# A change to a kernel

A Trainium2 kernel in raw Bass. Each change is traced through the code before it is run; then its result is given, and at the end why.

## The inputs

From the reference program:

~~~python
kernel_name = 'mk_sandwich_d1_jaxref_r8_7fdab2'
_drawn_inputs = setup_inputs
def setup_inputs(seed: int=0):
    np.random.seed(seed)
    _w = jnp.asarray
    def _L0_attn_setup():
        import jax, jax.numpy as jnp
        import numpy as np
        B, T, C, R = (8, 128, 128, 64)
        EPS = 1e-05
        key = jax.random.key(seed)
        ks = jax.random.split(key, 8)
        x = jax.random.normal(ks[0], (B, T, C), dtype=jnp.float32)
        W_attn = jax.random.normal(ks[1], (3 * C, C), dtype=jnp.float32) * 0.02
        W_proj = jax.random.normal(ks[2], (C, C), dtype=jnp.float32) * 0.02
        lora_attn_A = jax.random.normal(ks[3], (C, R), dtype=jnp.float32) * 0.02
        lora_attn_B = jax.random.normal(ks[4], (R, 3 * C), dtype=jnp.float32) * 0.02
        lora_proj_A = jax.random.normal(ks[5], (C, R), dtype=jnp.float32) * 0.02
        lora_proj_B = jax.random.normal(ks[6], (R, C), dtype=jnp.float32) * 0.02
        bn_gamma = jnp.ones((3 * C,), dtype=jnp.float32)
        bn_beta = jnp.zeros((3 * C,), dtype=jnp.float32)
        return {'x': x, 'W_attn': W_attn, 'W_proj': W_proj, 'lora_attn_A': lora_attn_A, 'lora_attn_B': lora_attn_B, 'lora_proj_A': lora_proj_A, 'lora_proj_B': lora_proj_B, 'bn_gamma': bn_gamma, 'bn_beta': bn_beta}
    _L0_attn_in = _L0_attn_setup()
    def _L0_ffn_setup():
        import jax, jax.numpy as jnp
        import numpy as np
        E = 16
        F_C = 2.0
        D = 128
        I = 4 * D
        IS = 2 * D
        B, S = (4, 128)
        key = jax.random.key(seed)
        ks = jax.random.split(key, 8)
        w = 0.02
        return {'hidden_states': jax.random.normal(ks[0], (B, S, D), dtype=jnp.float32), 'gate_w': jax.random.normal(ks[1], (E, D), dtype=jnp.float32) * w, 'Wg': jax.random.normal(ks[2], (E, I, D), dtype=jnp.float32) * w, 'Wu': jax.random.normal(ks[3], (E, I, D), dtype=jnp.float32) * w, 'Wd': jax.random.normal(ks[4], (E, D, I), dtype=jnp.float32) * w, 'Sg': jax.random.normal(ks[5], (IS, D), dtype=jnp.float32) * w, 'Su': jax.random.normal(ks[6], (IS, D), dtype=jnp.float32) * w, 'Sd': jax.random.normal(ks[7], (D, IS), dtype=jnp.float32) * w}
    _L0_ffn_in = _L0_ffn_setup()
    _d = {'L0_attn_x': _L0_attn_in['x'], 'L0_attn_W_attn': _L0_attn_in['W_attn'], 'L0_attn_W_proj': _L0_attn_in['W_proj'], 'L0_attn_lora_attn_A': _L0_attn_in['lora_attn_A'], 'L0_attn_lora_attn_B': _L0_attn_in['lora_attn_B'], 'L0_attn_lora_proj_A': _L0_attn_in['lora_proj_A'], 'L0_attn_lora_proj_B': _L0_attn_in['lora_proj_B'], 'L0_attn_bn_gamma': _L0_attn_in['bn_gamma'], 'L0_attn_bn_beta': _L0_attn_in['bn_beta'], 'L0_ffn_gate_w': _L0_ffn_in['gate_w'], 'L0_ffn_Wg': _L0_ffn_in['Wg'], 'L0_ffn_Wu': _L0_ffn_in['Wu'], 'L0_ffn_Wd': _L0_ffn_in['Wd'], 'L0_ffn_Sg': _L0_ffn_in['Sg'], 'L0_ffn_Su': _L0_ffn_in['Su'], 'L0_ffn_Sd': _L0_ffn_in['Sd']}
    _x0 = _d['L0_attn_x']
    _d['L0_attn_x'] = jax.random.normal(jax.random.fold_in(jax.random.key(seed), 1), (16, 256, 128), dtype=_x0.dtype)
    del _x0
    return _d
def setup_inputs(seed=0):
    import zlib
    import numpy as np
    out = dict(_drawn_inputs(seed))
    spreads = {'L0_attn_bn_gamma': (1.0, 0.2), 'L0_attn_bn_beta': (0.0, 0.1)}
    factors = {}
    for name, (base, spread) in spreads.items():
        noise = np.random.default_rng([zlib.crc32(name.encode()), seed]).standard_normal(out[name].shape)
        drawn = base * np.exp(spread * noise) if base else spread * noise
        out[name] = jnp.asarray(drawn.astype(out[name].dtype))
    for name, factor in factors.items():
        out[name] = (out[name] * factor).astype(out[name].dtype)
    return out
~~~

## The kernel

This version passes the check below. Parts that the changes do not touch are left out, as marked.

~~~python
from contextlib import ExitStack
import concourse.bass as bass
from concourse import mybir
F32 = mybir.dt.float32
BF16 = mybir.dt.bfloat16
F16 = mybir.dt.float16
I32 = mybir.dt.int32
ALU = mybir.AluOpType
ACT = mybir.ActivationFunctionType
AX = mybir.AxisListType.X
P = 128
EPS = 1e-5
MASKED = -1.0e30
ds = bass.ds
def pipeline(eng, body, steps, lo, hi, turn=2):
    for n in range(lo):
        body(n // turn, n % turn)
    with eng.Fori(lo // turn, hi // turn) as h:
        for k in range(turn):
            body(h, k)
    for n in range(hi, steps):
        body(n // turn, n % turn)
def stage(h, k, behind, count, turn=2):
    n = turn * h + k - behind
    if isinstance(n, int) and not 0 <= n < count:
        return None
    return n, h + (k - behind) // turn, (k - behind) % turn
# ... lines 28 to 53 stand in the diff
        def sb(name, shape, dt=F32):
            return ctx.enter_context(nc.sbuf_tensor(name, shape, dt))
        def sem(name):
            return ctx.enter_context(nc.semaphore(name))
        bank = [ctx.enter_context(nc.psum_tensor(f"bank{i}", [P, 512], F32)) for i in range(8)]
        x_sb = sb("x_sb", [P, NT, D])
        xT = sb("xT", [P, TOK])
        ident = sb("ident", [P, P])
        ident16 = sb("ident16", [P, P], BF16)
        causal = sb("causal", [P, 384], BF16)
        ones16 = sb("ones16", [P, P], BF16)
        before = sb("before", [P, P], BF16)
        differ = sb("differ", [P, P], F16)
        shift = sb("shift", [P, P], F16)
        same_expert = sb("same_expert", [P, P])
        neg_half = sb("neg_half", [P, 4])
# ... lines 70 to 87 stand in the diff
        wmp = sb("wmp", [P, D])
        wmpT = sb("wmpT", [P, D])
# ... lines 90 to 95 left out
        mix = sb("mix", [P, D])
        mix_bias = sb("mix_bias", [P, 1])
# ... lines 98 to 108 left out
        vals = sb("vals", [P, 2, 256])
        zT = sb("zT", [P, 2, 256])
        top = sb("top", [P, 2, 2])
        nbias = sb("nbias", [P, 2, 2])
        probs = sb("probs", [P, 2, 384])
# ... lines 114 to 119 left out
        veps2 = sb("veps2", [P, 2, 4])
        rstd2 = sb("rstd2", [P, 2, 4])
# ... lines 122 to 128 stand in the diff
        rinv = sb("rinv", [P, NT])
# ... lines 130 to 139 stand in the diff
        above = sb("above", [P, E, 32])
# ... lines 141 to 149 left out
        started = sb("started", [P, 2, CAP], F16)
# ... lines 151 to 160 stand in the diff
        sout = sb("sout", [P, 2, 4, D])
# ... lines 162 to 172 left out
        attn_loaded = sem("attn_loaded")
        ffn_loaded = sem("ffn_loaded")
# ... lines 175 to 194 left out
        z_done = sem("z_done")
        z_copied = sem("z_copied")
        scores_done = sem("scores_done")
        max_step = sem("max_step")
        exp_done = sem("exp_done")
        rsums_done = sem("rsums_done")
        probs_turned = sem("probs_turned")
        probsT_ready = sem("probsT_ready")
        xT_now_loaded = [sem(f"xT_now_loaded{i}") for i in range(2)]
        vals_done = sem("vals_done")
        vals_copied = sem("vals_copied")
        f_done = sem("f_done")
# ... lines 207 to 213 left out
        shift_ready = sem("shift_ready")
        xr_ready = sem("xr_ready")
        xr_stored = [sem(f"xr_stored{i}") for i in range(2)]
        xr_turned = sem("xr_turned")
        xrT_ready = sem("xrT_ready")
        xrT_kept = [sem(f"xrT_kept{i}") for i in range(2)]
        logits_done = sem("logits_done")
# ... lines 221 to 226 left out
        counted = sem("counted")
        counts_summed = sem("counts_summed")
        search_step = sem("search_step")
# ... lines 230 to 237 left out
        rank_dve = sem("rank_dve")
# ... lines 239 to 245 left out
        idx_step = sem("idx_step")
        gathered = [sem(f"gathered{i}") for i in range(2)]
# ... lines 248 to 256 left out
        eo_scaled = sem("eo_scaled")
        scattered = [sem(f"scattered{i}") for i in range(2)]
# ... lines 259 to 264 left out
        fin_ready_pool = sem("fin_ready_pool")
# ... lines 266 to 272 stand in the diff
        acc_v = acc.rearrange("(t q) d -> q t d", q=P)
        table_v = table.rearrange("(t q) r -> q t r", q=P)
        acc_sb = xT[:, :].rearrange("p (t d) -> p t d", d=D)
        block = ctx.enter_context(nc.Block())
        @block.sync
        def _(sp):
# ... lines 279 to 286 left out
            def load_now(n, k):
                need(sp, vals_done, n - 1)
                sp.dma_start(xT_now[:, k, :], xT[:, ds(256 * n, 256)]).then_inc(xT_now_loaded[k], 16)
            def body(h, k):
                if s := stage(h, k, -1, B):
                    load_now(s[0], s[2])
                if s := stage(h, k, 4, B):
# ... lines 294 to 299 stand in the diff
            load_now(0, 0)
            pipeline(sp, body, A_STEPS, A_LO, A_HI)
# ... lines 302 to 340 left out
        def _(pool):
            done = [0]
            def step(ins):
                done[0] += 1
                ins.then_inc(consts_step, 1)
                pool.wait_ge(consts_step, done[0])
# ... lines 347 to 369 left out
            step(nc.gpsimd.affine_select(out=before[:, :], in_=ones16[:, :], compare_op=ALU.is_gt, fill=0.0, base=0,
                                         pattern=[[1, P]], channel_multiplier=-1))
            step(nc.gpsimd.memset(shift[:], 0.0))
            step(diagonal(shift[:, :], 1.0, 1))
            step(nc.gpsimd.memset(differ[:], 0.0))
            step(diagonal(differ[:, :], 1.0, 0))
            step(diagonal(differ[:, :], -1.0, 1))
# ... lines 377 to 388 stand in the diff
            def body(h, k):
                if s := stage(h, k, 2, B + 2):
                    n, _, kk = s
# ... lines 392 to 404 left out
            def gather(s):
                n, _, k4 = s
                k = k4 % 2
                pool.wait_ge(score_stored, 16)
                pool.wait_ge(idx_step, PER_IDX * (n + 1))
                need(pool, xg_turned, n - 1)
                need(pool, kept, n - 1)
                pool.sem_inc(pool_waited, 1)
# ... lines 413 to 425 stand in the diff
                    pool.wait_ge(scattered[0], 16 * NS * (pair + 1))
# ... lines 427 to 433 stand in the diff
                    gather(s)
                if s := stage(h, k, 1, E, E_TURN):
                    scatter(s)
            for b in range(2):
                pool.wait_ge(xr_stored[b], 16 * (B // 2))
# ... lines 439 to 441 left out
            def last(h, k):
# ... lines 443 to 448 left out
                if s := stage(h, k, 1, NG):
# ... lines 450 to 452 left out
                    nc.gpsimd.tensor_tensor(x_sb[:, t, :], x_sb[:, t, :], acc_sb[:, t, :],
                                            ALU.add).then_inc(fin_ready_pool, 1)
            pipeline(pool, last, NG + 1, 2, NG)
        @block.tensor
# ... lines 457 to 463 stand in the diff
                nc.tensor.matmul(bank[4][:, 0:D], pat[:, :], pb[:, :], start=False, stop=True).then_inc(prep_pe, 1)
                pe.wait_ge(prep_act, 2)
                for j in range(3):
                    last = nc.tensor.transpose(bank[5][:, j * P:(j + 1) * P], wm_raw[:, j * D:(j + 1) * D], ident[:, :])
                last.then_inc(prep_pe, 1)
                nc.tensor.transpose(bank[6][:, 0:P], wmp[:, :], ident[:, :]).then_inc(prep_pe, 1)
# ... lines 470 to 499 left out
            for j in range(3):
                last = nc.tensor.matmul(bank[5][:, j:j + 1], wgram[:, j * D:(j + 1) * D], ones[:, 0:1],
# ... lines 502 to 507 left out
            nc.tensor.matmul(bank[5][:, 0:D], wns[:, 2, :], p2T[:, :], start=True, stop=True)
# ... lines 509 to 530 stand in the diff
                    pe.wait_ge(vals_copied, n + 1)
                    need(pe, f_ready, 2 * n)
                    nc.tensor.matmul(bank[5][:, 0:P], probsT[:, kk, 0:P], vals[:, kk, 0:P], start=True, stop=True)
                    nc.tensor.matmul(bank[5][:, P:256], probsT[:, kk, P:256], vals[:, kk, 0:P],
                                     start=True, stop=False)
# ... lines 536 to 570 stand in the diff
                last = nc.tensor.transpose(bank[0][:, a * P:(a + 1) * P],
                                           score[:, 8 * a:8 * a + 8, :].rearrange("p t e -> p (t e)"), ident[:, :])
            last.then_inc(score_turned, 1)
            for b in range(2):
                pe.wait_ge(xrT_kept[b], 16 * (B // 2))
            pe.wait_ge(consts_ready, 2)
            def shared(h, k):
                s0, s1 = stage(h, k, 0, NG), stage(h, k, 1, NG)
                def out_half(a):
                    if s1:
                        g, _, kk = s1
# ... lines 582 to 584 left out
                        for j in range(2 * a, 2 * a + 2):
                            for c in range(SC):
                                last = nc.tensor.matmul(bank[5][:, j * D:(j + 1) * D],
                                                        shid[:, kk, c, j * P:(j + 1) * P], sd[:, c, :],
# ... lines 589 to 598 stand in the diff
                        g = s0[0]
                        cols = ds(512 * g, 512)
# ... lines 601 to 614 stand in the diff
            pe.wait_ge(rank_dve, 8)
# ... lines 616 to 618 left out
            pe.wait_ge(rank_dve, 14)
# ... lines 620 to 655 left out
            def down(s):
                n, h, k4 = s
# ... lines 658 to 664 stand in the diff
                                                w_down[:, k, c * P:(c + 1) * P], start=c == 0, stop=c == IC - 1)
                last.then_inc(eo_done, 1)
# ... lines 667 to 684 left out
            turn_tokens((0, 0, 0))
# ... lines 686 to 698 stand in the diff
                nc.scalar.activation(wmp[:, :], bank[4][:, 0:D], ACT.Copy).then_inc(prep_act, 1)
                act.wait_ge(prep_pe, 4)
                nc.scalar.activation(wmT[:, :].rearrange("p (r k) -> p k r", k=3),
                                     bank[5][:, 0:384].rearrange("p (k r) -> p k r", k=3), ACT.Copy).then_inc(prep_act, 1)
                nc.scalar.activation(wmpT[:, :], bank[6][:, 0:P], ACT.Copy).then_inc(prep_act, 1)
# ... lines 704 to 707 left out
            def first_norm(h, k):
                if s := stage(h, k, 0, NG):
# ... lines 710 to 712 left out
                    for i in range(2, 4):
                        nc.scalar.activation(xn[:, kk, i, 0:D], x_sb[:, ds(4 * g + i, 1), :].rearrange("p a d -> p (a d)"),
                                             ACT.Identity, bias=shiftm[:, kk, i:i + 1],
                                             scale=rstd[:, kk, i:i + 1]).then_inc(ln1_done_act, 1)
                if s := stage(h, k, 1, NG):
                    g, _, kk = s
                    act.wait_ge(ln1_turned, g + 1)
                    nc.scalar.activation(xT[:, ds(512 * g, 512)], bank[kk][:, :], ACT.Copy).then_inc(xT_ready, 1)
                    if isinstance(g, int) and g == 1:
# ... lines 722 to 756 stand in the diff
                    nc.scalar.activation(xrT[:, kk, :], bank[6][:, 0:256], ACT.Copy).then_inc(xrT_ready, 1)
                if s0:
                    n, _, kk = s0
                    act.wait_ge(max_step, PER_MAX * (n + 1))
                    need(act, probs_turned, n - 1)
                    need(act, rsums_done, n - 1)
                    for j, (lo, hi) in enumerate(((0, P), (P, 384))):
# ... lines 764 to 769 stand in the diff
            act.wait_ge(score_turned, 1)
            nc.scalar.activation(by_expert[:, :], bank[0][:, :], ACT.Copy).then_inc(by_expert_ready, 1)
            def shared(h, k):
# ... lines 773 to 826 left out
        def _(dve):
# ... lines 828 to 893 left out
            nc.vector.tensor_reduce(outw_mean[:, :], outw_raw[:, :, :], AX, ALU.add).then_inc(fold_mean, 1)
            dve.wait_ge(fold_mean, 1)
            nc.vector.scalar_tensor_tensor(out=outw[:, :, :], in0=outw_mean[:, :].unsqueeze(2).to_broadcast([P, 2, D]),
                                           scalar=-1.0 / D, in1=outw_raw[:, :, :],
# ... lines 898 to 903 stand in the diff
                    need(dve, xr_ready, n - 1)
                    nc.vector.scalar_tensor_tensor(out=shift2[:, kk, :], in0=mv2[:, 1 - kk, 2:4, 0], scalar=-1.0,
                                                   in1=rstd2[:, 1 - kk, 2:4], op0=ALU.mult,
                                                   op1=ALU.mult).then_inc(shift_ready, 1)
                if s := stage(h, k, 3, B):
                    n, _, kk = s
# ... lines 910 to 932 left out
                if s := stage(h, k, 2, B + 2):
                    n, _, kk = s
# ... lines 935 to 939 left out
                    for j in range(4):
# ... lines 941 to 954 stand in the diff
            nc.vector.tensor_reduce(rmax[:, :], lg, AX, ALU.max).then_inc(soft_dve, 1)
# ... lines 956 to 959 left out
            nc.vector.tensor_reduce(rsum[:, :], logit[:, :, :], AX, ALU.add).then_inc(soft_dve, 1)
            dve.wait_ge(soft_dve, 3)
            nc.vector.reciprocal(rinv[:, :], rsum[:, :]).then_inc(soft_dve, 1)
            dve.wait_ge(soft_dve, 4)
# ... lines 964 to 999 stand in the diff
                dve.wait_ge(chunks_loaded, 16)
                ch = chunked[:, :, :].rearrange("p j e -> p e j")
                lw = least[:, :].unsqueeze(2).to_broadcast([P, E, 32])
                nc.vector.tensor_tensor(above[:, :, :], ch, lw, ALU.is_gt).then_inc(rank_dve, 1)
                nc.vector.tensor_tensor(equal[:, :, :], ch, lw, ALU.is_equal).then_inc(rank_dve, 1)
# ... lines 1005 to 1039 left out
            def index(s):
                n, h, k4 = s
                dve.wait_ge(looked_up, n + 1)
                lk = bank[0][:, 0:NS * 33].rearrange("p (t j) -> p t j", j=33)
                nc.vector.tensor_tensor(passed[:, :, :], lk[:, :, 0:32], slot_col[:, :, :], ALU.is_le).then_inc(idx_step, 1)
                dve.wait_ge(idx_step, PER_IDX * n + 1)
                nc.vector.tensor_reduce(passed_sum[:, :], passed[:, :, :], AX, ALU.add).then_inc(idx_step, 1)
                dve.wait_ge(idx_step, PER_IDX * n + 2)
# ... lines 1048 to 1059 stand in the diff
                n, _, k4 = s
                k = k4 % 2
# ... lines 1062 to 1073 left out
            def scale_out(s):
                n, h, k4 = s
                k = k4 % 2
# ... lines 1077 to 1082 stand in the diff
            def experts(h, k):
                this, following = stage(h, k, 0, E, E_TURN), stage(h, k, -1, E, E_TURN)
                later = stage(h, k, -3, E, E_TURN)
                def hidden(c):
                    if this:
                        n, _, kk = this
# ... lines 1089 to 1155 left out
def kernel(**inputs):
# ... lines 1157 to 1159 left out
    a = {k: np.asarray(v) for k, v in inputs.items()}
    x = a["L0_attn_x"]
# ... lines 1162 to 1182 stand in the diff
    args = {k: nc.dram_tensor(f"in_{k}", v.shape, mybir.dt.from_np(v.dtype), kind="ExternalInput").ap()
# ... lines 1184 to 1188 left out
~~~

## The check

Each version is built for the chip and then run in the instruction-level simulator with its race detector on. The run must end, and the outputs must be finite and agree with the reference within bounds. A version can fail by a data race, a semaphore race, a deadlock, NaN or inf, wrong values, a read of memory that it has not written, or a refusal by the build. The simulator fills memory that was never written with NaN and refuses most reads of bytes that still belong to an earlier tile.

## Change 1, to the kernel above

~~~diff
--- before.py
+++ after.py
@@ -28,26 +28,27 @@
 def need(eng, semaphore, value):
     if not isinstance(value, int) or value > 0:
         eng.wait_ge(semaphore, value)
-def build(nc, x, w_attn, w_proj, attn_a_t, attn_b, proj_a_t, proj_b, bn_gamma, bn_beta, gate_t, w_experts,
-          sg_t, su_t, sd_t, out):
+def build(nc, x, low_rank_in, attn_w_in, ffn_w_in, w_experts, out):
     TOK = x.shape[0]
     D = x.shape[1]
     NT = TOK // P
     B = TOK // 256
-    R = attn_b.shape[0]
-    E = gate_t.shape[1]
+    R = low_rank_in.shape[0]
+    E = w_experts.shape[0]
     CAP = TOK * 2 // E
     NS = CAP // P
     IC = w_experts.shape[2] // (3 * P)
     GU = 2 * IC * P
-    SC = sg_t.shape[1] // P
+    SC = (ffn_w_in.shape[1] - E) // (3 * P)
     NG = TOK // 512
     NCH = TOK // P
     ROW = D + E
-    BITS = 32
+    DIGITS = 15
+    FOUR_BIT = 21
+    LEFT = (2 * DIGITS - 2 - FOUR_BIT) // 2 + 1
     SCALE = float(D) ** -0.5
     W_UP = 64.0
-    assert D == P and CAP == 512 and E * 8 == P and NCH * E == 512 and NG * 4 == BITS
+    assert D == P and CAP == 512 and E * 8 == P and NCH * E == 512 and NG * 2 == DIGITS + 1
     table = nc.dram_tensor("token_table", [TOK, ROW], F32, kind="Internal").ap()
     acc = nc.dram_tensor("ffn_sum", [TOK, D], F32, kind="Internal").ap()
     with ExitStack() as ctx:
@@ -70,18 +71,20 @@
         slot_row = sb("slot_row", [P, CAP], F16)
         slot_col = sb("slot_col", [P, NS, 32])
         scan_keep = sb("scan_keep", [P, E, 32])
-        bit_shift = sb("bit_shift", [P, BITS], I32)
-        bit_next = sb("bit_next", [P, BITS], I32)
-        next_shift = sb("next_shift", [P, BITS], I32)
-        one_i = sb("one_i", [P, BITS], I32)
-        wa = sb("wa", [P, 3 * D])
-        aat = sb("aat", [R, P])
-        ab = sb("ab", [R, 3 * D])
-        wp = sb("wp", [P, D])
-        pat = sb("pat", [R, P])
-        pb = sb("pb", [R, D])
-        gamma = sb("gamma", [P, 3])
-        beta = sb("beta", [P, 3])
+        digits = sb("digits", [P, DIGITS + 1, 3], I32)
+        digit_shift = sb("digit_shift", [P, DIGITS + 1, 3], I32)
+        digit_clamped = sb("digit_clamped", [P, DIGITS + 1, 3], I32)
+        digit_bits = sb("digit_bits", [P, DIGITS + 1, 3], I32)
+        digit_flip = sb("digit_flip", [P, DIGITS, 3], I32)
+        place_shift = sb("place_shift", [P, 2, DIGITS, 3], I32)
+        four = sb("four", [P, DIGITS, 3])
+        four_bits = sb("four_bits", [P, DIGITS, 3], I32)
+        low_rank = sb("low_rank", [R, 6 * P])
+        aat, ab = low_rank[:, 0:P], low_rank[:, P:4 * P]
+        pat, pb = low_rank[:, 4 * P:5 * P], low_rank[:, 5 * P:6 * P]
+        attn_w = sb("attn_w", [P, 4 * D + 6])
+        wa, wp = attn_w[:, 0:3 * D], attn_w[:, 3 * D:4 * D]
+        gamma, beta = attn_w[:, 4 * D:4 * D + 3], attn_w[:, 4 * D + 3:4 * D + 6]
         wm_raw = sb("wm_raw", [P, 3 * D])
         wmT = sb("wmT", [P, 3 * D])
         wn = sb("wn", [P, 3, D])
@@ -122,7 +125,10 @@
         shift2 = sb("shift2", [P, 2, 2])
         xr = sb("xr", [P, 2, 2, D])
         xrT = sb("xrT", [P, 2, 256])
-        gate = sb("gate", [P, E])
+        ffn_w = sb("ffn_w", [P, 3 * SC * P + E])
+        sg, su = ffn_w[:, 0:SC * P], ffn_w[:, SC * P:2 * SC * P]
+        sd = ffn_w[:, 2 * SC * P:3 * SC * P].rearrange("p (c d) -> p c d", d=D)
+        gate = ffn_w[:, 3 * SC * P:]
         logit = sb("logit", [P, NT, E])
         rmax = sb("rmax", [P, NT])
         rsum = sb("rsum", [P, NT])
@@ -130,10 +136,11 @@
         score = sb("score", [P, NT, E])
         by_expert = sb("by_expert", [P, 512])
         hits = sb("hits", [P, 512], BF16)
-        cand = sb("cand", [P, 2, 1], I32)
-        cand_next = sb("cand_next", [P, 1], I32)
-        miss = sb("miss", [P, 1], I32)
-        count = sb("count", [P, 1])
+        cand = sb("cand", [P, 2, 3], I32)
+        cand_next = sb("cand_next", [P, 3], I32)
+        enough = sb("enough", [P, 7])
+        four_plus_digit = sb("four_plus_digit", [P, 1])
+        count = sb("count", [P, 7])
         least_wide = sb("least_wide", [P, P])
         least = sb("least", [P, E])
         chunked = sb("chunked", [P, 32, E])
@@ -151,10 +158,8 @@
         passed = sb("passed", [P, NS, 32])
         passed_sum = sb("passed_sum", [P, NS])
         idx_f = sb("idx_f", [P, NS])
-        idx = sb("idx", [P, 4, NS], I32)
-        sg = sb("sg", [P, SC * P])
-        su = sb("su", [P, SC * P])
-        sd = sb("sd", [P, SC, D])
+        idx_in = sb("idx_in", [P, 4, NS], I32)
+        idx_out = sb("idx_out", [P, 4, NS], I32)
         sgelu = sb("sgelu", [P, SC, 512])
         sup = sb("sup", [P, SC, 512])
         shid = sb("shid", [P, 2, SC, 512])
@@ -266,7 +271,7 @@
         fin_ready_dve = sem("fin_ready_dve")
         stored = sem("stored")
         PER_MAX, PER_IDX = 3, 4
-        A_STEPS, A_LO, A_HI = B + 5, 8, B - 2
+        A_STEPS, A_LO, A_HI = B + 6, 8, B - 2
         E_TURN, E_LO, E_HI = 4, 4, E - 4
         x_v = x.rearrange("(t q) d -> q t d", q=P)
         out_v = out.rearrange("(t q) d -> q t d", q=P)
@@ -294,6 +299,8 @@
                     n, _, kk = s
                     sp.wait_ge(xr_ready, n + 1)
                     sp.dma_start(table_v[:, ds(2 * n, 2), 0:D], xr[:, kk, :, :]).then_inc(xr_stored[kk], 16)
+                if s := stage(h, k, 5, B):
+                    n, _, kk = s
                     sp.wait_ge(xrT_ready, n + 1)
                     sp.dma_start(xT[:, ds(256 * n, 256)], xrT[:, kk, :]).then_inc(xrT_kept[kk], 16)
             sp.wait_ge(xT_ready, NG)
@@ -377,12 +384,18 @@
             step(nc.gpsimd.memset(same_expert[:], 0.0))
             for off in range(-(P // E) + 1, P // E):
                 step(diagonal(same_expert[:, :], 1.0, E * off))
-            step(nc.gpsimd.iota(bit_shift[:], pattern=[[-1, BITS]], base=BITS - 1, channel_multiplier=0))
+            step(nc.gpsimd.iota(digits[:], pattern=[[0, DIGITS + 1], [1, 3]], base=1, channel_multiplier=0))
+            step(nc.gpsimd.iota(digit_shift[:], pattern=[[-2, DIGITS + 1], [0, 3]], base=2 * DIGITS - 2,
+                                channel_multiplier=0))
+            step(nc.gpsimd.iota(place_shift[:, 0, :, :], pattern=[[-2, DIGITS], [0, 3]], base=2 * DIGITS - 2 - FOUR_BIT,
+                                channel_multiplier=0))
+            step(nc.gpsimd.iota(place_shift[:, 1, :, :], pattern=[[2, DIGITS], [0, 3]], base=FOUR_BIT - 2 * DIGITS + 2,
+                                channel_multiplier=0))
+            step(nc.gpsimd.memset(four[:], 4.0))
             step(nc.gpsimd.iota(slot_row[:], pattern=[[1, CAP]], base=0, channel_multiplier=0,
                                 allow_small_or_imprecise_dtypes=True))
             step(nc.gpsimd.iota(slot_col[:], pattern=[[P, NS], [0, 32]], base=0, channel_multiplier=1,
                                 allow_small_or_imprecise_dtypes=True))
-            step(nc.gpsimd.memset(one_i[:], 1))
             step(nc.gpsimd.memset(scan_keep[:], 1.0))
             step(nc.gpsimd.memset(scan_keep[:, :, 0:1], 0.0))
             nc.gpsimd.memset(rank_steps[:, :, 32:33], 1.0).then_inc(consts_ready, 1)
@@ -413,13 +426,13 @@
                 for t in range(NS):
                     nc.gpsimd.indirect_dma_start(
                         out=xg[:, k, t, :], out_offset=None, in_=table[:, :],
-                        in_offset=bass.IndirectOffsetOnAxis(ap=idx[:, k4, t:t + 1], axis=0)).then_inc(gathered[k], 16)
+                        in_offset=bass.IndirectOffsetOnAxis(ap=idx_in[:, k4, t:t + 1], axis=0)).then_inc(gathered[k], 16)
             def scatter(s):
                 n, h, k4 = s
                 k, pair = k4 % 2, 2 * h + k4 // 2
                 for g in range(2):
                     pool.wait_ge(sh_stored[g], 16 * (NG // 2))
-                pool.wait_ge(eo_scaled, n + 1)
+                pool.wait_ge(eo_scaled, 2 * (n + 1))
                 if k == 0:
                     need(pool, scattered[1], 16 * NS * pair)
                 else:
@@ -427,7 +440,7 @@
                 pool.sem_inc(pool_waited, 1)
                 for t in range(NS):
                     nc.gpsimd.indirect_dma_start(
-                        out=acc[:, :], out_offset=bass.IndirectOffsetOnAxis(ap=idx[:, k4, t:t + 1], axis=0),
+                        out=acc[:, :], out_offset=bass.IndirectOffsetOnAxis(ap=idx_out[:, k4, t:t + 1], axis=0),
                         in_=eo[:, k, t, :], in_offset=None, compute_op=ALU.add).then_inc(scattered[k], 16)
             def experts(h, k):
                 if s := stage(h, k, -2, E, E_TURN):
@@ -457,7 +470,7 @@
         def _(pe):
             pe.wait_ge(consts_ready, 1)
             def prepare():
-                pe.wait_ge(attn_loaded, 16 * 8)
+                pe.wait_ge(attn_loaded, 16 * 2)
                 nc.tensor.matmul(bank[3][:, 0:384], ident[:, :], wa[:, :], start=True, stop=False)
                 nc.tensor.matmul(bank[3][:, 0:384], aat[:, :], ab[:, :], start=False, stop=True).then_inc(prep_pe, 1)
                 nc.tensor.matmul(bank[4][:, 0:D], ident[:, :], wp[:, :], start=True, stop=False)
@@ -509,22 +522,33 @@
             nc.tensor.matmul(bank[6][:, 0:D], bv_wide[:, :], p2T[:, :], start=True, stop=True).then_inc(fold_pe, 1)
             pe.wait_ge(fold_dve, 19)
             pe.wait_ge(xT_ready, NG)
-            pe.wait_ge(ffn_loaded, 16 * 4)
+            pe.wait_ge(ffn_loaded, 16)
             def body(h, k):
                 s0, s1, s2 = stage(h, k, 0, B), stage(h, k, 1, B), stage(h, k, 2, B)
-                s4, s5 = stage(h, k, 4, B), stage(h, k, 5, B)
                 if s0:
-                    n = s0[0]
-                    need(pe, z_copied, n)
-                    nc.tensor.matmul(bank[0][:, 0:256], mix[:, :], xT[:, ds(256 * n, 256)],
-                                     start=True, stop=True).then_inc(z_done, 1)
-                if s5:
-                    n, _, kk = s5
-                    pe.wait_ge(xrT_ready, n + 1)
+                    n, _, kk = s0
+                    sp_bank = bank[1 + kk]
+                    need(pe, exp_done, 2 * (n - 1))
+                    nc.tensor.matmul(sp_bank[:, 0:384], ident16[:, :], causal[:, :], start=True, stop=False)
+                    pe.wait_ge(z_copied, n + 1)
+                    nc.tensor.matmul(sp_bank[:, 0:P], zT[:, kk, 0:P], xT[:, ds(256 * n, P)], start=False, stop=False)
+                    nc.tensor.matmul(sp_bank[:, P:384], zT[:, kk, P:256], xT[:, ds(256 * n, 256)],
+                                     start=False, stop=True).then_inc(scores_done, 1)
+                if s1:
+                    n, _, kk = s1
+                    pe.wait_ge(exp_done, 2 * n + 2)
+                    need(pe, probsT_ready, n)
+                    for j in range(3):
+                        last = nc.tensor.transpose(bank[3][:, j * P:(j + 1) * P], probs[:, kk, j * P:(j + 1) * P],
+                                                   ident[:, :])
+                    last.then_inc(probs_turned, 1)
+                if s := stage(h, k, 5, B):
+                    n, _, kk = s
+                    pe.wait_ge(xr_ready, n + 1)
+                    need(pe, xrT_ready, n)
                     for j in range(2):
-                        last = nc.tensor.matmul(bank[7][:, ds(2 * E * n + E * j, E)], xrT[:, kk, j * P:(j + 1) * P],
-                                                gate[:, :], start=True, stop=True)
-                    last.then_inc(logits_done, 1)
+                        last = nc.tensor.transpose(bank[6][:, j * P:(j + 1) * P], xr[:, kk, j, :], ident[:, :])
+                    last.then_inc(xr_turned, 1)
                 if s2:
                     n, _, kk = s2
                     pe.wait_ge(probsT_ready, n + 1)
@@ -536,35 +560,27 @@
                     nc.tensor.matmul(bank[5][:, P:256], probsT[:, kk, 256:384], vals[:, kk, P:256],
                                      start=False, stop=True).then_inc(f_done, 1)
                 if s0:
-                    n, _, kk = s0
-                    sp_bank = bank[1 + kk]
-                    need(pe, exp_done, 2 * (n - 1))
-                    nc.tensor.matmul(sp_bank[:, 0:384], ident16[:, :], causal[:, :], start=True, stop=False)
-                    pe.wait_ge(z_copied, n + 1)
-                    nc.tensor.matmul(sp_bank[:, 0:P], zT[:, kk, 0:P], xT[:, ds(256 * n, P)], start=False, stop=False)
-                    nc.tensor.matmul(sp_bank[:, P:384], zT[:, kk, P:256], xT[:, ds(256 * n, 256)],
-                                     start=False, stop=True).then_inc(scores_done, 1)
-                    pe.wait_ge(xT_now_loaded[kk], 16 * (s0[1] + 1))
+                    n, hh, kk = s0
+                    pe.wait_ge(xT_now_loaded[kk], 16 * (hh + 1))
                     need(pe, vals_copied, n)
                     for j in range(2):
                         last = nc.tensor.matmul(bank[4][:, j * P:(j + 1) * P], xT_now[:, kk, j * P:(j + 1) * P],
                                                 outw[:, 0, :], start=True, stop=True)
                     last.then_inc(vals_done, 1)
-                if s1:
-                    n, _, kk = s1
-                    pe.wait_ge(exp_done, 2 * n + 2)
-                    need(pe, probsT_ready, n)
-                    for j in range(3):
-                        last = nc.tensor.transpose(bank[3][:, j * P:(j + 1) * P], probs[:, kk, j * P:(j + 1) * P],
-                                                   ident[:, :])
-                    last.then_inc(probs_turned, 1)
-                if s4:
-                    n, _, kk = s4
-                    pe.wait_ge(xr_ready, n + 1)
-                    need(pe, xrT_ready, n)
+                if s := stage(h, k, -1, B):
+                    turn_queries(s[0])
+                if s := stage(h, k, 5, B):
+                    n, _, kk = s
+                    pe.wait_ge(xrT_ready, n + 1)
                     for j in range(2):
-                        last = nc.tensor.transpose(bank[6][:, j * P:(j + 1) * P], xr[:, kk, j, :], ident[:, :])
-                    last.then_inc(xr_turned, 1)
+                        last = nc.tensor.matmul(bank[7][:, ds(2 * E * n + E * j, E)], xrT[:, kk, j * P:(j + 1) * P],
+                                                gate[:, :], start=True, stop=True)
+                    last.then_inc(logits_done, 1)
+            def turn_queries(n):
+                need(pe, z_copied, n)
+                nc.tensor.matmul(bank[0][:, 0:256], mix[:, :], xT[:, ds(256 * n, 256)],
+                                 start=True, stop=True).then_inc(z_done, 1)
+            turn_queries(0)
             pipeline(pe, body, A_STEPS, A_LO, A_HI)
             pe.wait_ge(soft_dve, 5)
             for a in range(4):
@@ -589,10 +605,10 @@
                                                         start=c == 0, stop=c == SC - 1)
                         if a == 1:
                             last.then_inc(sh_out_done, 1)
-                def sum_counts(j):
-                    if s0:
-                        pe.wait_ge(counted, 4 * s0[0] + j + 1)
-                        nc.tensor.matmul(bank[6][:, 0:1], same_expert[:, :], count[:, :],
+                def sum_counts(c):
+                    if s0 and not (isinstance(s0[0], int) and SC * s0[0] + c >= DIGITS):
+                        pe.wait_ge(counted, SC * s0[0] + c + 1)
+                        nc.tensor.matmul(bank[6][:, 0:7], same_expert[:, :], count[:, :],
                                          start=True, stop=True).then_inc(counts_summed, 1)
                 for c in range(SC):
                     if s0:
@@ -601,14 +617,12 @@
                         need(pe, sh_gelu, SC * (g - 1) + c + 1)
                         nc.tensor.matmul(bank[1 + c][:, :], sg[:, c * P:(c + 1) * P], xT[:, cols],
                                          start=True, stop=True).then_inc(sh_gate_done, 1)
-                    sum_counts(2 * c)
-                    if s0:
                         need(pe, sh_up, SC * (g - 1) + c + 1)
                         nc.tensor.matmul(bank[3 + c][:, :], su[:, c * P:(c + 1) * P], xT[:, cols],
                                          start=True, stop=True).then_inc(sh_up_done, 1)
-                    sum_counts(2 * c + 1)
+                    sum_counts(c)
                     out_half(c)
-            pipeline(pe, shared, NG + 1, 4, NG)
+            pipeline(pe, shared, NG + 1, 4, NG - 2)
             pe.wait_ge(consts_ready, 2)
             pe.wait_ge(rank_dve, 1)
             nc.tensor.transpose(bank[0][:, 0:E], least_wide[0:E, :], ident[0:E, 0:E]).then_inc(rank_pe, 1)
@@ -658,7 +672,7 @@
                 k = k4 % 2
                 pe.wait_ge(down_loaded[k], 16 * (2 * h + k4 // 2 + 1))
                 pe.wait_ge(hid_done, IC * (n + 1))
-                need(pe, eo_scaled, n - 1)
+                need(pe, eo_scaled, 2 * (n - 1))
                 for t in range(NS):
                     for c in range(IC):
                         last = nc.tensor.matmul(bank[6 + k][:, t * D:(t + 1) * D], hid[:, k, c, t * P:(t + 1) * P],
@@ -686,13 +700,9 @@
             pipeline(pe, experts, E + 1, E_LO, E_HI, E_TURN)
         @block.scalar
         def _(act):
-            for dst, src in ((aat, attn_a_t), (ab, attn_b), (wa, w_attn.rearrange("(r k) c -> r (k c)", k=3)),
-                             (wp, w_proj), (pat, proj_a_t), (pb, proj_b), (gamma, bn_gamma), (beta, bn_beta)):
-                act.dma_start(dst[:, :], src).then_inc(attn_loaded, 16)
-            act.dma_start(gate[:, :], gate_t).then_inc(ffn_loaded, 16)
-            act.dma_start(sg[:, :], sg_t).then_inc(ffn_loaded, 16)
-            act.dma_start(su[:, :], su_t).then_inc(ffn_loaded, 16)
-            act.dma_start(sd[:, :, :], sd_t.rearrange("(c p) d -> p c d", p=P)).then_inc(ffn_loaded, 16)
+            act.dma_start(low_rank[:, :], low_rank_in).then_inc(attn_loaded, 16)
+            act.dma_start(attn_w[:, :], attn_w_in).then_inc(attn_loaded, 16)
+            act.dma_start(ffn_w[:, :], ffn_w_in).then_inc(ffn_loaded, 16)
             def prepare():
                 act.wait_ge(prep_pe, 2)
                 nc.scalar.activation(wm_raw[:, :], bank[3][:, 0:384], ACT.Copy).then_inc(prep_act, 1)
@@ -722,35 +732,14 @@
                         prepare()
             pipeline(act, first_norm, NG + 1, 4, NG)
             def body(h, k):
-                s0, s1, s4 = stage(h, k, 0, B), stage(h, k, 1, B), stage(h, k, 4, B)
-                if s0:
-                    n, _, kk = s0
-                    act.wait_ge(z_done, n + 1)
-                    need(act, scores_done, n - 1)
-                    nc.scalar.activation(zT[:, kk, :], bank[0][:, 0:256], ACT.Identity,
-                                         bias=mix_bias[:, 0:1]).then_inc(z_copied, 1)
-                if s4:
-                    n, hh, kk = s4
-                    act.wait_ge(shift_ready, n + 1)
-                    need(act, xr_turned, n - 1)
-                    need(act, xr_stored[kk], 16 * hh)
-                    for j in range(2):
-                        last = nc.scalar.activation(
-                            xr[:, kk, j, :], x_sb[:, ds(2 * n + j, 1), :].rearrange("p a d -> p (a d)"),
-                            ACT.Identity, bias=shift2[:, kk, j:j + 1], scale=rstd2[:, 1 - kk, 2 + j:3 + j])
-                    last.then_inc(xr_ready, 1)
-                if s0:
-                    n, _, kk = s0
-                    act.wait_ge(vals_done, n + 1)
-                    need(act, f_done, n - 1)
-                    nc.scalar.activation(vals[:, kk, :], bank[4][:, 0:256], ACT.Copy).then_inc(vals_copied, 1)
-                if s1:
-                    n, _, kk = s1
+                s0 = stage(h, k, 0, B)
+                if s := stage(h, k, 1, B):
+                    n, _, kk = s
                     act.wait_ge(probs_turned, n + 1)
                     need(act, f_done, n - 1)
                     nc.scalar.activation(probsT[:, kk, :], bank[3][:, 0:384], ACT.Copy).then_inc(probsT_ready, 1)
-                if s4:
-                    n, hh, kk = s4
+                if s := stage(h, k, 5, B):
+                    n, hh, kk = s
                     act.wait_ge(xr_turned, n + 1)
                     need(act, logits_done, n - 1)
                     need(act, xrT_kept[kk], 16 * hh)
@@ -764,6 +753,27 @@
                         nc.scalar.activation(probs[:, kk, lo:hi], bank[1 + kk][:, lo:hi], ACT.Exp,
                                              bias=nbias[:, kk, j:j + 1], scale=SCALE,
                                              accum_out=psums[:, kk, j:j + 1]).then_inc(exp_done, 1)
+                    act.wait_ge(vals_done, n + 1)
+                    need(act, f_done, n - 1)
+                    nc.scalar.activation(vals[:, kk, :], bank[4][:, 0:256], ACT.Copy).then_inc(vals_copied, 1)
+                if s := stage(h, k, -1, B):
+                    copy_queries(s[0], s[2])
+                if s := stage(h, k, 4, B):
+                    n, hh, kk = s
+                    act.wait_ge(shift_ready, n + 1)
+                    need(act, xr_turned, n - 1)
+                    need(act, xr_stored[kk], 16 * hh)
+                    for j in range(2):
+                        last = nc.scalar.activation(
+                            xr[:, kk, j, :], x_sb[:, ds(2 * n + j, 1), :].rearrange("p a d -> p (a d)"),
+                            ACT.Identity, bias=shift2[:, kk, j:j + 1], scale=rstd2[:, 1 - kk, 2 + j:3 + j])
+                    last.then_inc(xr_ready, 1)
+            def copy_queries(n, k):
+                act.wait_ge(z_done, n + 1)
+                need(act, scores_done, n - 1)
+                nc.scalar.activation(zT[:, k, :], bank[0][:, 0:256], ACT.Identity,
+                                     bias=mix_bias[:, 0:1]).then_inc(z_copied, 1)
+            copy_queries(0, 0)
             pipeline(act, body, A_STEPS, A_LO, A_HI)
             act.wait_ge(soft_dve, 2)
             nc.scalar.activation(logit[:, :, :], logit[:, :, :], ACT.Exp).then_inc(soft_exp, 1)
@@ -898,6 +908,14 @@
                                            op0=ALU.mult, op1=ALU.add).then_inc(fold_dve, 1)
             dve.wait_ge(fold_dve, 19)
             def body(h, k):
+                if s := stage(h, k, 0, B):
+                    n, _, kk = s
+                    dve.wait_ge(scores_done, n + 1)
+                    for j, (lo, hi) in enumerate(((0, P), (P, 384))):
+                        nc.vector.tensor_reduce(top[:, kk, j:j + 1], bank[1 + kk][:, lo:hi], AX,
+                                                ALU.max).then_inc(max_step, 1)
+                    dve.wait_ge(max_step, PER_MAX * n + 2)
+                    nc.vector.tensor_scalar(nbias[:, kk, :], top[:, kk, :], -SCALE, None, ALU.mult).then_inc(max_step, 1)
                 if s := stage(h, k, 4, B):
                     n, _, kk = s
                     dve.wait_ge(norm_pow, n + 2)
@@ -941,14 +959,6 @@
                         nc.vector.bn_aggr(mv2[:, kk, j, :], stat2[:, kk, j, :]).then_inc(norm_aggr, 1)
                     dve.wait_ge(norm_aggr, 4 * n + 4)
                     nc.vector.tensor_scalar(veps2[:, kk, :], mv2[:, kk, :, 1], EPS, None, ALU.add).then_inc(norm_var, 1)
-                if s := stage(h, k, 0, B):
-                    n, _, kk = s
-                    dve.wait_ge(scores_done, n + 1)
-                    for j, (lo, hi) in enumerate(((0, P), (P, 384))):
-                        nc.vector.tensor_reduce(top[:, kk, j:j + 1], bank[1 + kk][:, lo:hi], AX,
-                                                ALU.max).then_inc(max_step, 1)
-                    dve.wait_ge(max_step, PER_MAX * n + 2)
-                    nc.vector.tensor_scalar(nbias[:, kk, :], top[:, kk, :], -SCALE, None, ALU.mult).then_inc(max_step, 1)
             pipeline(dve, body, A_STEPS, A_LO, A_HI)
             dve.wait_ge(logits_done, B)
             lg = bank[7][:, :].rearrange("p (t e) -> p t e", e=E)
@@ -964,36 +974,53 @@
             nc.vector.tensor_tensor(score[:, :, :], logit[:, :, :], rinv[:, :].unsqueeze(2).to_broadcast([P, NT, E]),
                                     ALU.mult).then_inc(soft_dve, 1)
             dve.wait_ge(consts_ready, 2)
-            nc.vector.tensor_scalar(next_shift[:, :], bit_shift[:, :], -1.0, 0.0, ALU.add, ALU.max).then_inc(search_step, 1)
+            nc.vector.tensor_scalar(digit_clamped[:, :, :], digit_shift[:, :, :], 0.0, None, ALU.max).then_inc(search_step, 1)
             dve.wait_ge(search_step, 1)
-            nc.vector.tensor_tensor(bit_next[:, :], one_i[:, :], next_shift[:, :],
+            nc.vector.tensor_tensor(digit_bits[:, :, :], digits[:, :, :], digit_clamped[:, :, :],
                                     ALU.logical_shift_left).then_inc(search_step, 1)
             dve.wait_ge(search_step, 2)
-            nc.vector.tensor_copy(cand[:, 0, :], bit_next[:, 0:1]).then_inc(search_step, 1)
-            nc.vector.memset(bit_next[:, BITS - 1:BITS], 0).then_inc(search_step, 1)
-            nc.vector.tensor_scalar(bit_shift[:, :], bit_shift[:, :], 30.0, None, ALU.min).then_inc(search_step, 1)
+            nc.vector.memset(digit_bits[:, DIGITS:, :], 0).then_inc(search_step, 1)
+            nc.vector.tensor_copy(cand[:, 0, :], digit_bits[:, 0, :]).then_inc(search_step, 1)
+            nc.vector.memset(count[:, 3:7], float(CAP)).then_inc(search_step, 1)
+            for side, digits_there, op in ((0, slice(0, LEFT), ALU.logical_shift_left),
+                                           (1, slice(LEFT, DIGITS), ALU.logical_shift_right)):
+                nc.vector.tensor_tensor(four_bits[:, digits_there, :], four[:, digits_there, :].bitcast(I32),
+                                        place_shift[:, side, digits_there, :], op).then_inc(search_step, 1)
+            dve.wait_ge(search_step, 3)
+            nc.vector.tensor_tensor(digit_flip[:, :, :], digit_bits[:, 0:DIGITS, :], digit_bits[:, 1:, :],
+                                    ALU.bitwise_xor).then_inc(search_step, 1)
+            dve.wait_ge(search_step, 8)
+            nc.vector.tensor_tensor(digit_flip[:, :, :], digit_flip[:, :, :], four_bits[:, :, :],
+                                    ALU.bitwise_xor).then_inc(search_step, 1)
             dve.wait_ge(by_expert_ready, 1)
-            FIRST, PER = 5, 3
-            with dve.Fori(0, BITS // 2) as h:
+            FIRST, PER = 9, 3
+            def search(i, k, side):
+                dve.wait_ge(search_step, FIRST + PER * i)
+                for j in range(3):
+                    last = nc.vector.tensor_scalar(hits[:, :], by_expert[:, :], cand[:, k, j:j + 1].bitcast(F32), None,
+                                                   ALU.is_ge, ALU.add, accum_out=count[:, j:j + 1])
+                last.then_inc(counted, 1)
+                nc.vector.tensor_tensor(cand_next[:, :], cand[:, k, :],
+                                        digit_flip[:, ds(i, 1), :].rearrange("p a j -> p (a j)"),
+                                        ALU.bitwise_xor).then_inc(search_step, 1)
+                dve.wait_ge(counts_summed, i + 1)
+                nc.vector.tensor_scalar(enough[:, :], bank[6][:, 0:7], float(CAP), None,
+                                        ALU.is_ge, ALU.add, accum_out=four_plus_digit[:, :]).then_inc(search_step, 1)
+                dve.wait_ge(search_step, FIRST + PER * i + 2)
+                nc.vector.scalar_tensor_tensor(out=cand[:, 1 - k, :], in0=four_plus_digit[:, :].bitcast(I32).to_broadcast([P, 3]),
+                                               scalar=place_shift[:, side, ds(i, 1), 0], in1=cand_next[:, :],
+                                               op0=(ALU.logical_shift_left, ALU.logical_shift_right)[side],
+                                               op1=ALU.bitwise_xor).then_inc(search_step, 1)
+            for i in range(LEFT):
+                search(i, i % 2, 0)
+            with dve.Fori(LEFT // 2, DIGITS // 2) as h:
                 for k in range(2):
-                    i = 2 * h + k
-                    dve.wait_ge(search_step, FIRST + PER * i)
-                    nc.vector.tensor_scalar(hits[:, :], by_expert[:, :], cand[:, k, :].bitcast(F32), None, ALU.is_ge,
-                                            ALU.add, accum_out=count[:, :]).then_inc(counted, 1)
-                    nc.vector.tensor_tensor(cand_next[:, :], cand[:, k, :], bit_next[:, ds(i, 1)],
-                                            ALU.bitwise_or).then_inc(search_step, 1)
-                    dve.wait_ge(counts_summed, i + 1)
-                    nc.vector.tensor_scalar(miss[:, :], bank[6][:, 0:1], float(CAP), None,
-                                            ALU.is_lt).then_inc(search_step, 1)
-                    dve.wait_ge(search_step, FIRST + PER * i + 2)
-                    nc.vector.scalar_tensor_tensor(out=cand[:, 1 - k, :], in0=miss[:, :],
-                                                   scalar=bit_shift[:, ds(i, 1)], in1=cand_next[:, :],
-                                                   op0=ALU.logical_shift_left,
-                                                   op1=ALU.bitwise_xor).then_inc(search_step, 1)
-            dve.wait_ge(search_step, FIRST + PER * BITS)
+                    search(2 * h + k, k, 1)
+            search(DIGITS - 1, 0, 1)
+            dve.wait_ge(search_step, FIRST + PER * DIGITS)
             def ranks():
                 nc.vector.tensor_copy(least_wide[0:E, :],
-                                      cand[0:E, 0, :].bitcast(F32).to_broadcast([E, P])).then_inc(rank_dve, 1)
+                                      cand[0:E, 1, 0:1].bitcast(F32).to_broadcast([E, P])).then_inc(rank_dve, 1)
                 dve.wait_ge(rank_pe, 1)
                 nc.vector.tensor_copy(least[:, :], bank[0][:, 0:E]).then_inc(rank_dve, 1)
                 dve.wait_ge(rank_dve, 2)
@@ -1048,12 +1075,11 @@
                 nc.vector.scalar_tensor_tensor(out=idx_f[:, :], in0=lk[:, :, 32], scalar=32.0, in1=passed_sum[:, :],
                                                op0=ALU.mult, op1=ALU.add).then_inc(idx_step, 1)
                 dve.wait_ge(idx_step, PER_IDX * n + 3)
-                need(dve, scattered[k4 % 2], 16 * NS * (2 * h + k4 // 2 - 1))
-                nc.vector.tensor_scalar(idx[:, k4, :], idx_f[:, :], -32.0, None, ALU.add).then_inc(idx_step, 1)
+                nc.vector.tensor_scalar(idx_in[:, k4, :], idx_f[:, :], -32.0, None, ALU.add).then_inc(idx_step, 1)
             def keep_scores(s):
                 n, h, k4 = s
                 dve.wait_ge(gathered[k4 % 2], 16 * NS * (2 * h + k4 // 2 + 1))
-                need(dve, eo_scaled, n - 3)
+                need(dve, eo_scaled, 2 * (n - 3))
                 nc.vector.tensor_scalar(weight[:, k4, :].unsqueeze(2), xg[:, k4 % 2, :, ds(D + n, 1)], 1.0 / W_UP, None,
                                         ALU.mult).then_inc(kept, 1)
             def weights_lo(s):
@@ -1077,6 +1103,7 @@
                 dve.wait_ge(eo_done, n + 1)
                 dve.wait_ge(kept, n + 1)
                 need(dve, scattered[k], 16 * NS * (2 * h + k4 // 2))
+                nc.vector.tensor_copy(idx_out[:, k4, :], idx_in[:, k4, :]).then_inc(eo_scaled, 1)
                 nc.vector.tensor_tensor(eo[:, k, :, :], bank[6 + k][:, :].rearrange("p (t d) -> p t d", d=D),
                                         weight[:, k4, :].unsqueeze(2).to_broadcast([P, NS, D]),
                                         ALU.mult).then_inc(eo_scaled, 1)
@@ -1162,21 +1189,15 @@
     wg, wu, wd = a["L0_ffn_Wg"], a["L0_ffn_Wu"], a["L0_ffn_Wd"]
     n_exp, hidden, d = wg.shape
     down = wd.transpose(0, 2, 1).reshape(n_exp, hidden // P, P, d).transpose(0, 2, 1, 3).reshape(n_exp, P, hidden)
+    shared_down = a["L0_ffn_Sd"].T.reshape(-1, P, d).transpose(1, 0, 2).reshape(P, -1)
     arrays = {
         "x": x.reshape(-1, d),
-        "w_attn": a["L0_attn_W_attn"],
-        "w_proj": a["L0_attn_W_proj"],
-        "attn_a_t": a["L0_attn_lora_attn_A"].T,
-        "attn_b": a["L0_attn_lora_attn_B"],
-        "proj_a_t": a["L0_attn_lora_proj_A"].T,
-        "proj_b": a["L0_attn_lora_proj_B"],
-        "bn_gamma": a["L0_attn_bn_gamma"].reshape(3, d).T,
-        "bn_beta": a["L0_attn_bn_beta"].reshape(3, d).T,
-        "gate_t": a["L0_ffn_gate_w"].T,
+        "low_rank": np.concatenate([a["L0_attn_lora_attn_A"].T, a["L0_attn_lora_attn_B"], a["L0_attn_lora_proj_A"].T,
+                                    a["L0_attn_lora_proj_B"]], axis=1),
+        "attn_w": np.concatenate([a["L0_attn_W_attn"].reshape(d, 3 * d), a["L0_attn_W_proj"],
+                                  a["L0_attn_bn_gamma"].reshape(3, d).T, a["L0_attn_bn_beta"].reshape(3, d).T], axis=1),
+        "ffn_w": np.concatenate([a["L0_ffn_Sg"].T, a["L0_ffn_Su"].T, shared_down, a["L0_ffn_gate_w"].T], axis=1),
         "w_experts": np.concatenate([wg.transpose(0, 2, 1), wu.transpose(0, 2, 1), down], axis=2),
-        "sg_t": a["L0_ffn_Sg"].T,
-        "su_t": a["L0_ffn_Su"].T,
-        "sd_t": a["L0_ffn_Sd"].T,
     }
     arrays = {k: np.ascontiguousarray(v) for k, v in arrays.items()}
     nc = bacc.Bacc("TRN2", target_bir_lowering=False, num_devices=1)
~~~

### Trace

1. Diff in order.
- `build` takes `low_rank_in, attn_w_in, ffn_w_in`; `DIGITS = 15`, `FOUR_BIT = 21`, `LEFT` replace `BITS`.
- Weight tiles become slices of `low_rank`, `attn_w`, `ffn_w`; search tiles become three lanes wide; `count` is [P,7].
- `idx` splits into `idx_in` and `idx_out`.
- `A_STEPS` is B+6; the `xrT` store moves to stage 5.
- Pool writes the digit tables; gather reads `idx_in`, scatter reads `idx_out`, and `eo_scaled` counts double.
- PE, ACT and DVE attention bodies are reordered: queries one step ahead, `xr` transpose at stage 5.
- `sum_counts` runs once per c into `bank[6][:, 0:7]`; its pipeline's Fori ends at NG-2.
- Loads: `attn_loaded` 32, `ffn_loaded` 16. DVE search is radix 4. Host arrays are concatenated.

2. Shapes. TOK=4096, B=16, NT=32, NG=8, E=16, CAP=512, so `NG * 2 == DIGITS + 1` is 16 == 16. `low_rank` is 128+384+128+128 = 768 = 6P on 64 rows. `attn_w` is 384+128+6. `W_attn.reshape(d, 3*d)` puts rows 3r..3r+2 in row r, as "(r k) c -> r (k c)" did. `ffn_w` is 768+16 = 784, so SC=(784-16)//384=2. `shared_down` has [p, c, d] order, matching `sd`. The call of `build` is left out; array order equals parameter order in both versions, although in the new one the names differ, so a positional call fits. SBUF growth is small.

3. Loads: two DMAs give 32 and PE waits `16 * 2`; one gives 16 and PE waits 16. Any other waiter on these semaphores lies in left-out lines; the printed waits agree.

4. Are the digit tables right? `digit_shift` is 28,26,...,0,-2, clamped at 0. Row 0 of `digit_bits` is {1,2,3}<<28; row 15 is set to 0. Softmax scores are at most 1.0 = 0x3F800000, under 0x40000000, so thirty bits suffice. 4.0 to 7.0 are 0x40800000 plus digit<<21. LEFT=(28-21)//2+1=4: left shifts 7,5,3,1 for i=0..3; right shifts 2i-7 are 1 at i=4 and 21 at i=14. `four_bits` uses the same shift, so the bits of 4.0, overflow included, cancel in the XOR; the Trainium skill says in its VectorE scalar-operand page that logical shifts and XOR are exact on the 32-bit lane.

5. One trip: lane j holds base|digit_bits[i][j]. `cand_next` removes that, adds row i+1 and `four_bits`; the last operation turns `four_bits` into digit<<shift. At i=14 row 15 is zero, so all lanes equal the threshold, written to `cand[:, 1, :]`, which `cand[0:E, 1, 0:1]` reads. Correct.

6. Is the digit right? `count[:, 3:7]` is 512 on each partition, summed over eight to 4096, always enough, which contributes 4. The three real lanes are monotone, so the total is 4+digit.

7. `search_step` counts: clamp 1, bits 2, row-15 memset 3, cand 4, count 5, two `four_bits` 6 and 7, first flip 8, second 9. The waits 1, 2, 3, 8 and FIRST=9 each cover their operands. Per trip there are three increments, and `FIRST + PER * i + 2` covers `four_plus_digit`. The loop is 0..3 static, Fori(2,7) for 4..13, then 14: fifteen.

8. Do three writes of `hits` with no wait race? They are on one VectorE FIFO, nobody reads `hits`, and the accumulators are separate columns. The skill describes ACT/DVE queues as strict FIFO and the next unheld operation may start early, but the hazard it measures is read-after-write, absent here. `last.then_inc(counted, 1)` follows all three in the FIFO. It remains a small risk.

9. PE side: Fori covers g=4,5; 6,7,8 are static. At g=7, c=1, 15 >= DIGITS skips. Totals of `counted` and `counts_summed` are 15. Can bank 6 be overwritten while read? The matmul for i+1 waits `counted` i+2, issued after DVE waited 9+3(i+1), past the `enough` read. The old order already put a `sh_up` wait before a count the search needed, so no new cycle arises.

10. Attention at step t=10. PE scores(10) needs `exp_done` 18 (ACT step 8) and `z_copied` 11 (ACT step 9). Turning probs(9) needs `exp_done` 20, from ACT step 9. Turning xr(5) needs `xr_ready` 6, from the end of ACT step 9. f(8) needs `probsT_ready` 9, from ACT step 9. vals(10) needs `xT_now` from SP step 9. queries(11) needs `z_copied` 11. Logits(5) need ACT's step-10 `xrT`, whose input PE has already turned. ACT step 10 then needs PE step 10 items in that order; exp(10) needs DVE's max, now first. No cycle.

11. Slots: zT slot 1 for query 11 needs `scores_done` 10, so scores(9) is read. vals(10) needs `f_done` 9, so f(8) is done. nbias(10) overwrites nbias(8), whose exps preceded scores(10). Bank 0 follows `z_copied`, bank 3 `probsT_ready`, bank 6 `xrT_ready`. All are closed by printed lines.

12. `rstd2`: does xr(n), now last in ACT's step, race Pool's refill at n+3? In the middle, f(n+3) follows the xr(n) transpose on PE. In the tail, n=13, no f exists; the deciding Pool lines are left out. xr(13) stays at step 17 and the DVE gate `need(dve, xr_ready, n - 1)` is the same value, so the move creates no printed conflict.

13. Ends: step 0 calls queries(1) after the prelude's 0; step 14 calls 15; step 15 gives none. Stage 5 finishes n=15 at step 20; step 21 is idle. Fori steps 8..13 keep n within 3..14. xT block n is rewritten only after xr(n), long after its reads.

14. `idx_in`: the removed wait was on `scattered`. Scatter now reads `idx_out`, written after `need(dve, scattered[k], 16 * NS * (2 * h + k4 // 2))`, which covers n-2 and hence n-4. Could index(n) precede the copy for n-4? The old wait needed scatter(n-4), itself after scale_out(n-4), so DVE's unchanged order has scale_out first. Gather(n-4) was waited by `keep_scores`. The copy's own input is ordered by `kept` after `gathered`.

15. `eo_scaled`: Pool waits 2(n+1), PE 2(n-1), `keep_scores` 2(n-3); each is twice the old count, and the second increment is on the `eo` write. Consistent.

16. Weighing: no printed line fails. The riskiest new access is scatter's read of `idx_out`, closed by `pool.wait_ge(eo_scaled, 2 * (n + 1))` and by the `scattered` wait before its rewrite. Residual doubt lies with the unwaited `hits` writes and left-out lines. The forecast is a pass.

Verdict before the run: it passes the check (chance of passing: 82 in 100).

### Result

The version failed with a data race.

~~~text
RaceCondition: Single-core race (core 0)
WRITE(hits) without proper synchronization with prior op WRITE(hits) which is DVE instruction #431, but this WRITE is only synchronized with DVE instructions through #430.
Prior Instruction I-4431 : DVE TensorScalarPtr wait:S[search_step]>=9 out=[dt.bfloat16@hits_set:[[512, 128], [1, 512]], dt.float32@count_set:[[7, 128], [1, 1]]] in=[dt.float32@by_expert_set:[[512, 128], [1, 512]], dt.float32@cand_set:[[6, 128], [1, 1]]] op0=AluOpType.is_ge reverse0=False op1=AluOpType.add reverse1=False apply_transpose=False is_tensor_scalar_addr=False is_scalar_tensor_tensor=False is_tensor_tensor_scan=False negate_second_output=False 
Current Instruction I-4432 : DVE TensorScalarPtr out=[dt.bfloat16@hits_set:[[512, 128], [1, 512]], dt.float32@count_set+1:[[7, 128], [1, 1]]] in=[dt.float32@by_expert_set:[[512, 128], [1, 512]], dt.float32@cand_set+1:[[6, 128], [1, 1]]] op0=AluOpType.is_ge reverse0=False op1=AluOpType.add reverse1=False apply_transpose=False is_tensor_scalar_addr=False is_scalar_tensor_tensor=False is_tensor_tensor_scan=False negate_second_output=False 
~~~

## Trying a fix

The message names two DVE instructions: I-4431 waits for `search_step` >= 9, so it is lane 0 of trip 0 (`FIRST` is 9), and I-4432 writes `count_set+1`, lane 1, with no wait. The `for j in range(3)` loop that the change added gives all three lanes the output `hits[:, :]`. Lane 1 is synchronized only through #430 while lane 0's write is #431, a write after a write that queue order does not cover. Lane 2 repeats it. The old trip wrote `hits` once, behind a `search_step` wait. Either a wait or an explicit drain between lanes, or separate bytes, is needed. Separate bytes leave `counted`, `search_step` and the PE side as they are. Across trips, each lane's rewrite follows the `search_step` wait, whose last increment comes from an instruction behind all three lanes.

~~~diff
--- before.py
+++ after.py
@@ -136,5 +136,5 @@
         score = sb("score", [P, NT, E])
         by_expert = sb("by_expert", [P, 512])
-        hits = sb("hits", [P, 512], BF16)
+        hits = sb("hits", [P, 3, 512], BF16)
         cand = sb("cand", [P, 2, 3], I32)
         cand_next = sb("cand_next", [P, 3], I32)
@@ -998,5 +998,5 @@
                 dve.wait_ge(search_step, FIRST + PER * i)
                 for j in range(3):
-                    last = nc.vector.tensor_scalar(hits[:, :], by_expert[:, :], cand[:, k, j:j + 1].bitcast(F32), None,
+                    last = nc.vector.tensor_scalar(hits[:, j, :], by_expert[:, :], cand[:, k, j:j + 1].bitcast(F32), None,
                                                    ALU.is_ge, ALU.add, accum_out=count[:, j:j + 1])
                 last.then_inc(counted, 1)
~~~

The three lanes now write disjoint columns of `hits` and disjoint columns of `count`, and only read `by_expert` and `cand`, so no lane needs an earlier one. No semaphore count changes. `hits` grows by 2 KiB per partition; the whole space total cannot be added up from the printed lines. A later fault may have been hidden, most likely in the expert phase or in the reordered tail, but the printed waits there agree. A pass is likely. Chance of passing: 80 in 100.

The patched version passed the check.

The run confirms that disjoint `hits` slices remove the reported overlap and that nothing behind it fails the check; the patched version was not run on a chip. The patch cures the fault by separating the bytes, with no added wait and no changed count. It gives up 2 KiB per partition, which the build accepted, and keeps the whole radix-4 search. That no left-out line uses `hits` in a way the new shape breaks rests on the passing run, not on printed code.

## Why change 1 failed

The deciding rule comes from the message: two overlapping VectorE writes of one SBUF buffer need a semaphore wait or an explicit drain between them, and queue order does not count, even for a scratch output. Before the change, `hits` was written once per trip, and the wait on `search_step` at the head of the next trip stood between two writes.

On a chip, the printed code shows no reader of `hits`; only the accumulators feed the matmul. The order of the discarded writes therefore cannot change the result, so likely only the checker objects (not run on a chip).

The trace in hindsight. Step 8 went wrong. It asked exactly this question, "Do three writes of `hits` with no wait race?", and closed it on "one VectorE FIFO, nobody reads `hits`". It assumed that queue order satisfies the race detector for two writes and that an unread buffer is exempt. The measured hazard it cited, a read after a write, does not show that a write after a write needs no wait in this check.

The printed code gave a warning: the two `digit_flip` writes, which overlap, have `dve.wait_ge(search_step, 8)` between them, though that pair also has a read. Step 16 then left the place as residual doubt. Its sentence that no printed line fails is false for the same reason, since the `hits` loop is printed, and it named scatter's read of `idx_out` as the riskiest access instead. The patched version needed a change at this place alone.

To carry over. When one VectorE instruction becomes several, check every SBUF output, scratch outputs that nobody reads included, for a second write of the same bytes with no semaphore wait or explicit drain between; this detector does not take VectorE queue order alone as synchronization between two such writes. The rule does not carry over to TensorE's writes of PSUM from one row tile: the two matmuls into `bank[3][:, 0:384]` in `prepare` have no wait between them and pass.
